# A change to a kernel

A Trainium2 kernel in Tile. Each change is traced through the code before it is run; then its result is given, and at the end why.

## The inputs

From the reference program:

~~~python
kernel_name = 'mk_gnn_preln_d4_gnn_r8_9b9afd'
~~~

The reference program's inputs, by name, type and shape:

~~~text
x: float32 [1250, 512]
src: int32 [20000]
dst: int32 [20000]
L0_gnn_W_l: float32 [512, 512]
L0_gnn_b_l: float32 [512]
L0_gnn_W_r: float32 [512, 512]
L0_gnn_gamma: float32 [512]
L0_gnn_beta: float32 [512]
L1_gnn_norm1_g: float32 [512]
L1_gnn_norm1_b: float32 [512]
L1_gnn_norm2_g: float32 [512]
L1_gnn_norm2_b: float32 [512]
L1_gnn_W_conv: float32 [512, 512]
L1_gnn_b_conv: float32 [512]
L1_gnn_Wq: float32 [512, 512]
L1_gnn_Wk: float32 [512, 512]
L1_gnn_Wv: float32 [512, 512]
L1_gnn_Wo: float32 [512, 512]
L1_gnn_proj: float32 [256, 64]
L2_gnn_Ws: float32 [8, 512, 64]
L2_gnn_Wb: float32 [8, 64]
L2_gnn_a_w: float32 [8, 128]
L2_gnn_a_b: float32 [8]
L3_gnn_W: float32 [512, 1536]
~~~

## The kernel

This version passes the check below. Parts that the changes do not touch are left out, as marked.

~~~python
from contextlib import ExitStack
import concourse.bass as bass
import concourse.tile as tile
from concourse import mybir
from concourse.masks import make_identity
from concourse._compat import with_exitstack
F32 = mybir.dt.float32
F32R = mybir.dt.float32r
F16 = mybir.dt.float16
BF16 = mybir.dt.bfloat16
I32 = mybir.dt.int32
AF = mybir.ActivationFunctionType
ALU = mybir.AluOpType
AX = mybir.AxisListType
PSUM = bass.MemoryType.PSUM
DRAM = bass.MemoryType.DRAM
N, D, E = 1250, 512, 20000
KD = D // 128
H, DH = 8, 64
VECS = ("b_l", "gamma", "beta", "n1g", "n1b", "n2g", "n2b", "b_conv")
NT = 10
TAIL = N - 9 * 128
NP = NT * 128
WN, NW = 10, 125
CAP, STEP = 256, 32
ROWS = (E - CAP) // STEP + 1
# ... lines 27 to 31 left out
STEEP = float(2.0 ** 100)
TINY = 1e-30
GS = 256.0
class Fast:
    def __init__(self, ctx, tc, a, dbg=None):
        self.ctx, self.tc, self.nc, self.a, self.dbg = ctx, tc, tc.nc, a, dbg
        nc = self.nc
        self.right = ctx.enter_context(ExitStack())
        self.wpool = self.right.enter_context(tc.tile_pool(name="wts", bufs=1, side="right"))
        self.cpool = self.right.enter_context(ExitStack())
        cp = self.cpool.enter_context(tc.tile_pool(name="cnt", bufs=1, side="right"))
        self.C = cp.tile([128, NT, N], F16, name="fC")
        dram = ctx.enter_context(tc.tile_pool(name="dram", bufs=1, space=DRAM))
        self.Ld = dram.tile([128, NT, N], F32, name="fLd")
# ... lines 46 to 66 stand in the diff
        self.first = first
        self.eps = const.tile([128, 1], F32, name="feps")
        nc.vector.memset(self.eps, EPS)
        self.ones = const.tile([128, 128], F32, name="fones")
        nc.vector.memset(self.ones, 1.0)
        self.tiny = const.tile([128, 1], F32, name="ftiny")
        nc.vector.memset(self.tiny, 2.0 ** -60)
        self.flags = const.tile([128, 8], F32, name="flags")
        nc.vector.memset(self.flags, 0.0)
# ... lines 76 to 83 stand in the diff
    def load_x(self, b0, b1):
        rows = self.a["x"][: 9 * 128, :].rearrange("(b p) d -> p b d", p=128)
        self.nc.sync.dma_start(self.x[:, b0:b1, :], rows[:, b0:b1, :])
    def bank(self, ps, name):
        return ps.tile([128, 512], F32, tag="mm", name=name)
    def windows(self, pool, ps):
        nc = self.nc
        ff = pool.tile([1, ROWS], F32, name="first_f")
        nc.vector.tensor_copy(ff, self.first)
        one = pool.tile([128, 512], F32, name="one_row")
        nc.vector.memset(one, 1.0)
        lt = pool.tile([128, 512], F32, name="lt")
        cnt = pool.tile([128, 2], F32, name="cnt")
        for i, (c0, c1) in enumerate(((0, 512), (512, ROWS))):
            pf = self.bank(ps, f"pf_{i}")
            nc.tensor.matmul(pf[:NW, : c1 - c0], lhsT=self.ones[:1, :NW], rhs=ff[:, c0:c1], start=True, stop=True)
            nc.vector.scalar_tensor_tensor(lt[:NW, : c1 - c0], pf[:NW, : c1 - c0], self.low[:NW],
                                           one[:NW, : c1 - c0], op0=ALU.is_lt, op1=ALU.mult,
                                           accum_out=cnt[:NW, i : i + 1])
        nc.vector.tensor_scalar(cnt[:NW, 0:1], cnt[:NW, 0:1], cnt[:NW, 1:2], -1.0, op0=ALU.add, op1=ALU.add)
        nc.vector.tensor_scalar(cnt[:NW, 0:1], cnt[:NW, 0:1], 0.0, None, op0=ALU.max)
        idx = pool.tile([128, 1], I32, name="idx")
        nc.vector.tensor_copy(idx[:NW], cnt[:NW, 0:1])
        self.got = []
        for i, nm in enumerate(("dst", "src")):
            g = pool.tile([128, CAP], I32, name=f"got_{nm}")
            nc.gpsimd.indirect_dma_start(out=g[:NW], out_offset=None, in_=self.tabs[i],
                                         in_offset=bass.IndirectOffsetOnAxis(ap=idx[:NW, :1], axis=0))
            self.got.append(g)
    def codes(self, pool, keep, ps):
        nc = self.nc
# ... lines 115 to 122 stand in the diff
        valid = pool.tile([128, 1], F32, name="valid")
        nc.vector.memset(valid, 0.0)
        nc.vector.scalar_tensor_tensor(ok[:NW], rel[:NW], float(WN), ok[:NW], op0=ALU.is_lt, op1=ALU.mult,
                                       accum_out=valid[:NW])
        nc.vector.tensor_scalar(hi[:NW], src[:NW], 7, None, op0=ALU.arith_shift_right)
# ... lines 128 to 133 stand in the diff
                                           accum_out=deg[:NW, r : r + 1])
        rd = pool.tile([128, 2, WN], F32, name="rd")
        nc.vector.tensor_scalar(rd[:NW, 0, :], deg[:NW], 1.0, GS, op0=ALU.max, op1=ALU.mult)
# ... lines 137 to 157 stand in the diff
        nc.gpsimd.iota(ids, pattern=[[1, 128], [0, 4]], base=0, channel_multiplier=0,
                       allow_small_or_imprecise_dtypes=True)
        flat = codes.rearrange("p c w j -> p c (w j)")
        NG = (NW + 1) * 2 // 4
        for g0 in range(0, NG, 5):
            ng = min(5, NG - g0)
            oh = []
            for i, w in ((0, NT * WN), (1, 128)):
                t = pool.tile([128, 5, w, 4], F16, tag=f"oh{i}", name=f"oh{i}_{g0}", bufs=2)
# ... lines 167 to 169 left out
                oh.append(t)
            for w0 in range(g0 * 2, min(g0 * 2 + 10, NW), 5):
                pc = self.bank(ps, f"pc_{w0}")[:, : NT * 5 * WN].rearrange("p (a w r) -> p a w r", a=NT, w=5)
                for w in range(w0, w0 + 5):
                    for j in range(2):
                        c = 2 * w + j - 4 * g0
                        nc.tensor.matmul(pc[:, :, w - w0, :], lhsT=oh[1][:, c // 4, :, c % 4],
                                         rhs=oh[0][:, c // 4, :, c % 4].rearrange("p (a b) -> p a b", b=WN),
# ... lines 178 to 186 stand in the diff
    def degrees(self, pool):
        t = pool.tile([128, 2, N], F32, name="frdeg")
# ... lines 189 to 199 stand in the diff
                nc.vector.tensor_scalar(raw[:, k, :], raw[:, k, :], scale[:, k : k + 1], None, op0=ALU.mult)
        hi = self.wpool.tile([128, KD, D], F32R, tag=slots[0], name=f"{name}_hi")
# ... lines 202 to 208 stand in the diff
        for g0, g1 in groups:
            n = g1 - g0
            mv = self.stat.tile([128, n, 2], F32, tag="mv", name=f"mv_{tag}{g0}")
            for b in range(g0, g1):
                st = self.stat.tile([128, 6], F32, tag="bnst", name=f"bnst_{tag}{b}", bufs=4)
                nc.vector.bn_stats(st, x[:, b, :])
                nc.vector.bn_aggr(mv[:, b - g0, :], st)
            rs = self.stat.tile([128, n], F32, tag="lnrs", name=f"lnrs_{tag}{g0}")
# ... lines 217 to 220 left out
            for b in range(g0, g1):
                h = pool.tile([128, D], F32, tag="hb", name=f"h_{tag}{b}", bufs=2)
                nc.scalar.activation(h, x[:, b, :], AF.Relu, scale=rs[:, b - g0 : b - g0 + 1],
                                     bias=nb[:, b - g0 : b - g0 + 1])
                yield b, h
    def transposed(self, h, b, hT, ps, tag):
        nc = self.nc
        pt = self.bank(ps, f"pt_{tag}{b}").rearrange("p (k n) -> p k n", k=KD)
        for k in range(KD):
            nc.tensor.transpose(pt[:, k, :], h[:, k * 128 : (k + 1) * 128], self.ident)
        c = slice(b * 128, (b + 1) * 128)
        nc.scalar.copy(hT[0][:, :, c], pt)
        nc.vector.tensor_sub(hT[1][:, :, c], pt, hT[0][:, :, c].bitcast(F32))
    def project(self, hT, b, w, ps, name):
        pp = self.bank(ps, name)
        c = slice(b * 128, (b + 1) * 128)
        n = 0
        for k in range(KD):
            for i, j in ((0, 0), (0, 1), (1, 0)):
                self.nc.tensor.matmul(pp, lhsT=hT[i][:, k, c], rhs=w[j][:, k, :], start=(n == 0),
                                      stop=(n == 3 * KD - 1))
                n += 1
        return pp
    def projectT(self, hT, w, f, ps, name, m=128):
        for c0, c1 in COLS:
            pp = self.bank(ps, f"{name}_{c0}")[:m, : c1 - c0]
# ... lines 247 to 253 left out
    def split16(self, pg, g, b, flag, name):
        nc = self.nc
        nc.scalar.mul(g[0][:, b, :], pg, GS)
        nc.vector.scalar_tensor_tensor(g[1][:, b, :], pg, GS, g[0][:, b, :], op0=ALU.mult, op1=ALU.subtract)
        junk = self.stat.tile([128, D], BF16, tag="junk", name=f"junk_{name}{b}")
        nc.scalar.activation(junk, pg, AF.Square, accum_out=flag[:, b : b + 1])
    def in_range(self, sq, i, scale):
        nc = self.nc
        m = self.stat.tile([128, 1], F32, tag="mxsq", name=f"mxsq_{i}")
        nc.vector.tensor_reduce(m, sq, AX.X, ALU.add)
        nc.vector.tensor_scalar(m, m, (65000.0 / scale) ** 2, None, op0=ALU.is_le)
        nc.vector.tensor_scalar(self.flags[:, i : i + 1], m, -1.0, 1.0, op0=ALU.mult, op1=ALU.add)
    def aggregate(self, g, f, ps, name):
        for c0, c1 in COLS:
            pa = self.bank(ps, f"{name}_{c0}")[:, : c1 - c0]
# ... lines 269 to 275 left out
    def stats(self, y, c, st):
        self.nc.vector.bn_stats(st[:, c, :], y[:, COLS[c][0] : COLS[c][1]])
    def new_stats(self, name):
        return self.stat.tile([128, 3, 6], F32, tag="bst", name=f"bst_{name}", bufs=6)
    def norm(self, st, name, gamma, beta, sc=None, sh=None):
        nc = self.nc
        mv = self.stat.tile([128, 2], F32, tag="bmv", name=f"bmv_{name}")
        nc.vector.bn_aggr(mv, st)
        if sc is None:
            sc = self.stat.tile([128, 1], F32, tag="bsc", name=f"bsc_{name}", bufs=8)
            sh = self.stat.tile([128, 1], F32, tag="bsh", name=f"bsh_{name}", bufs=8)
        nc.scalar.activation(sc, mv[:, 1:2], AF.Sqrt, bias=self.eps)
        nc.vector.reciprocal(sc, sc)
        nc.vector.tensor_mul(sc, sc, gamma)
        nc.vector.scalar_tensor_tensor(sh, mv[:, 0:1], sc, beta, op0=ALU.mult, op1=ALU.subtract)
        nc.vector.tensor_scalar(sh, sh, -1.0, None, op0=ALU.mult)
        return sc, sh
    def add_transposed(self, y, f, ps, name, func, sc, sh):
        nc = self.nc
        for c, (c0, c1) in enumerate(COLS):
            nc.scalar.activation(y[:, c0:c1], y[:, c0:c1], func, scale=sc, bias=sh)
            b0, b1 = 4 * c, min(4 * c + 4, NT)
            pz = self.bank(ps, f"{name}_{c}").rearrange("p (b n) -> p b n", b=4)
            for b in range(b0, b1):
                nc.tensor.transpose(pz[:, b - b0, :], y[:, b * 128 : (b + 1) * 128], self.ident)
            xf = self.x[:, b0:b1, f * 128 : (f + 1) * 128]
            nc.vector.tensor_add(xf, xf, pz[:, : b1 - b0, :])
    def layers01(self):
        tc, nc, a = self.tc, self.nc, self.a
        col = self.cols
        with ExitStack() as left, ExitStack() as right:
            def pool(stack, name, side="left", **kw):
                return stack.enter_context(tc.tile_pool(name=name, side=side, **kw))
            ps = pool(left, "ps01", bufs=8, space=PSUM)
            lp = pool(left, "l01", bufs=1)
            g = [lp.tile([128, NT, D], F16, name=f"g{i}") for i in range(2)]
            y = lp.tile([128, KD, NP], F32, name="yT")
            nc.gpsimd.memset(y[:, :, N:], 0.0)
            sq = lp.tile([128, 2, NT], F32, name="sq01")
            hp = pool(right, "hTp", side="right", bufs=1)
            hT = [hp.tile([128, KD, NP], F32R, name=f"hT{i}") for i in range(2)]
            def rows0(b):
                pg = self.project(hT, b, wl, ps, f"pg0_{b}")
# ... lines 319 to 325 stand in the diff
                        nc.gpsimd.tensor_add(self.x[:, b, :], self.x[:, b, :], h)
                        if b == 1:
# ... lines 328 to 338 stand in the diff
                        rows0(b)
                    for f in range(KD):
                        for c0, c1, pp in self.projectT(hT, wr, f, ps, f"pr_{f}"):
# ... lines 342 to 357 stand in the diff
                        if got is None:
                            continue
                        c0, c1, pa = got
                        t = tp.tile([128, 512], F32, tag="t", name=f"t0_{f}_{c0}")[:, : c1 - c0]
# ... lines 362 to 377 stand in the diff
            wk, wq, wv = (self.load_w(a[n], n, t) for n, t in (("Wk", "C"), ("Wq", "D"), ("Wv", "E")))
            ap = pool(left, "att", bufs=1)
            att = Attention(self, ap, y)
            sts = [self.new_stats(f"l1a{k}") for k in range(KD)]
            with tc.tile_pool(name="hbp1", bufs=1) as hbp:
                for b, h in self.layernorm_relu("l1", hbp):
                    self.transposed(h, b, hT, ps, "l1")
                    c = slice(b * 128, (b + 1) * 128)
                    nc.gpsimd.tensor_add(y[:, :, c], hT[0][:, :, c].bitcast(F32), hT[1][:, :, c].bitcast(F32))
                    if b in (5, 9):
# ... lines 388 to 394 stand in the diff
                self.stats(y[:, k, :], 2, sts[k])
                self.norm(sts[k], f"l1a{k}", col["n1g"][:, k : k + 1], col["n1b"][:, k : k + 1],
                          sc[:, k : k + 1], sh[:, k : k + 1])
            for i in range(7, 10):
                att.project(ps, wq, wk, wv, i)
            pcw = self.bank(ps, "pcw")
            for f in range(KD):
                for k in range(KD):
                    nc.tensor.matmul(pcw[:, f : f + 1], lhsT=wc_raw[:, k, f * 128 : (f + 1) * 128],
                                     rhs=sh[:, k : k + 1], start=(k == 0), stop=(k == KD - 1))
            cw = up.tile([128, KD], F32, name="cw")
            nc.vector.tensor_copy(cw, pcw[:, :KD])
            wc = self.split_w(wc_raw, "wconv", "AC", scale=sc)
            wo = self.load_w(a["Wo"], "Wo", "D")
            side = att.rest(ps, self, wo)
            for b in range(NT):
                pg = self.project(hT, b, wc, ps, f"pg1_{b}")
                self.split16(pg, g, b, sq[:, 1, :], "g1")
                for _ in range(3):
                    next(side, None)
            right.close()
            with tc.tile_pool(name="tmp1", bufs=2, side="right") as tp:
                def norm1(f):
                    at, st = att.outT[:, f, :], self.new_stats(f"l1b{f}")
                    nc.vector.tensor_add(y[:, f, :256], y[:, f, :256], at)
# ... lines 420 to 428 stand in the diff
                        for _ in range(2 if f == 0 else 1):
                            if not done and next(side, "end") == "end":
                                done = True
                                nc.sync.dma_start(self.x, self.xd)
                        if got is None:
                            continue
                        c0, c1, pa = got
                        n = c1 - c0
                        t = tp.tile([128, 512], F32, tag="t", name=f"t1_{f}_{c0}")[:, :n]
                        u = tp.tile([128, 512], F32, tag="u", name=f"u1_{f}_{c0}")[:, :n]
                        nc.vector.tensor_scalar(u, has[:, c0:c1], cw[:, f : f + 1], col["b_conv"][:, f : f + 1],
                                                op0=ALU.mult, op1=ALU.add)
                        nc.vector.tensor_mul(t, pa, rdeg[:, c0:c1])
# ... lines 442 to 453 stand in the diff
        tc, nc, a = self.tc, self.nc, self.a
        with ExitStack() as left:
            def pool(name, stack=left, **kw):
                return stack.enter_context(tc.tile_pool(name=name, **kw))
            gp = pool("gat", bufs=1)
            wx = gp.tile([128, NT, H, DH + 1], F32, name="wx")
            nc.gpsimd.memset(wx[:, :, :, DH:], 1.0)
            prow = [gp.tile([128, N], F32, name=f"prow{i}") for i in range(2)]
            pq = gp.tile([128, NT, 2, H], F32, name="pq")
            e1, e2, rho, bq = (gp.tile([128, NT, H], F32, name=n) for n in ("e1", "e2", "rho", "bq"))
            sel = gp.tile([H, H, 128], F32R, name="sel")
            nc.vector.tensor_copy(sel, self.ident[:H, :H, None].to_broadcast([H, H, 128]))
            rows = [gp.tile([64, N], F32R, name=f"prows{i}") for i in range(2)]
            def sources(hd, b0=0, b1=NT):
                if b0 == 0:
                    us[hd] = ([up.tile([128, NT, 2, DH + 1], F16, tag=f"u{i}", name=f"u{i}_{hd}") for i in range(2)],
                              [up.tile([128, NT, DH + 1], F16, tag=f"n{i}", name=f"n{i}_{hd}") for i in range(2)])
# ... lines 471 to 473 left out
                for i, e in enumerate((e1, e2)):
                    nc.gpsimd.tensor_mul(t[:, b, i, :], wx[:, b, hd, :],
                                         e[:, b, hd : hd + 1].to_broadcast([128, b1 - b0, DH + 1]))
                nc.scalar.copy(f[0][:, b], t[:, b])
# ... lines 478 to 480 left out
            def destination(hd, c, pool, tag):
# ... lines 482 to 486 left out
                nc.scalar.copy(prow[hd % 2][:, c0:c1], pb[:, : c1 - c0])
            us = {}
            up = pool("gu", bufs=2)
            with ExitStack() as inner:
# ... lines 491 to 493 left out
                ws_raw = self.load_w(a["WsR"], "ws", "A")
                other = self.wpool.tile([128, KD, D], F32, tag="E", name="rows_g")
                arow = [other[:, i, :] for i in range(2)]
                wb = t0.tile([128, D], F32, name="wbrow")
                for t, v in zip(arow + [wb], (a["a_l"], a["a_r"], a["Wb"])):
                    nc.sync.dma_start(t, bass.AP(tensor=v.tensor, offset=v.offset, ap=[[0, 128], [1, D]]))
# ... lines 500 to 503 left out
                nc.vector.tensor_reduce(bias, small[:, :DH], AX.X, ALU.add)
# ... lines 505 to 507 left out
                for k in range(KD):
                    for i in range(2):
                        d = other[:, 2 + i, :]
                        nc.gpsimd.tensor_mul(d, ws_raw[:, k, :], arow[i])
                        nc.vector.tensor_reduce(wa[:, k, 32 * i : 32 * i + H],
                                                d.rearrange("p (h e) -> p h e", h=H), AX.X, ALU.add)
# ... lines 514 to 517 left out
                ws = self.split_w(ws_raw, "ws", "CB")
                hT = [t0.tile([128, KD, NP], F32R, name=f"hT2{i}") for i in range(2)]
                sq = t0.tile([128, NT], F32, name="sq2")
                def rows2(b):
                    pw = self.project(hT, b, ws, ps, f"pwx_{b}")
                    nc.vector.tensor_add(wx[:, b, :, :DH], pw.rearrange("p (h e) -> p h e", h=H),
                                         wb.rearrange("p (h e) -> p h e", h=H))
                    junk = self.stat.tile([128, D], BF16, tag="junk", name=f"junk_wx{b}")
                    nc.scalar.activation(junk.rearrange("p (h e) -> p h e", h=H), wx[:, b, :, :DH], AF.Square,
# ... lines 527 to 545 left out
                for b0 in (0, 8):
                    nb = min(8, NT - b0)
                    pt = self.bank(ps, f"pqt{b0}").rearrange("p (b r) -> p b r", b=8)
# ... lines 549 to 576 left out
            tp = pool("g1", bufs=2)
# ... lines 578 to 653 left out
    def layer3(self, out):
        tc, nc, a = self.tc, self.nc, self.a
        with ExitStack() as left:
            def pool(name, stack=left, **kw):
                return stack.enter_context(tc.tile_pool(name=name, **kw))
# ... lines 659 to 668 left out
            with ExitStack() as inner:
                hp = pool("hTp3", inner, bufs=1, side="right")
# ... lines 671 to 673 left out
                def rows3(b):
                    pv = self.project(hT, b, self.w3v, ps, f"pv3_{b}")
# ... lines 676 to 683 left out
                for f in range(KD):
                    for c0, c1, pp in self.projectT(hT, self.w3q, f, ps, f"pq3_{f}"):
                        for i in range(2):
                            r, o = slice(i * 64, i * 64 + 64), slice((1 - i) * 64, (1 - i) * 64 + 64)
                            hi = qs[r, 2 * f + i, c0:c1]
# ... lines 689 to 693 left out
                for f in range(KD):
                    for c0, c1, pp in self.projectT(hT, w, f, ps, f"pk3_{f}"):
                        for i in range(2):
                            r = slice(i * 64, i * 64 + 64)
                            hi = khh[r, 2 * f + i, c0:c1]
# ... lines 699 to 706 left out
            tp = pool("l3t", bufs=2)
# ... lines 708 to 711 left out
            X, Y = NX * 128, NT - NX
# ... lines 713 to 715 left out
            lc, dens, xs, accs, ets, eys = {}, {}, {}, {}, {}, {}
            def block(i):
                lc[i] = tp.tile([128, N], F32, tag="lc", name=f"lc_{i}")
# ... lines 719 to 722 left out
            def scores(n, i, hd):
                hp, r, c = hd // 2, slice((hd % 2) * 64, (hd % 2) * 64 + 64), slice(i * 128, (i + 1) * 128)
# ... lines 725 to 741 left out
            def flip(n):
                e = es[n % 4]
                pt = ps_t.tile([128, Y, 128], F32, tag="t", name=f"pt3_{n}")
                for b in range(Y):
                    nc.tensor.transpose(pt[:, b, :], e[:, X + b * 128 : X + (b + 1) * 128], self.ident)
                y = eys[n] = tp.tile([128, 2, Y, 128], F16, tag="ey", name=f"ey_{n}", bufs=6)
                nc.vector.tensor_copy(y[:, 0], pt)
                nc.vector.tensor_sub(y[:, 1], pt, y[:, 0])
            def values(n, i, hd):
                et, ey = ets.pop(n), eys.pop(n)
# ... lines 752 to 754 left out
                for k, b in enumerate([*range(NX, NT), *range(NX)]):
                    w, bb = (et, b) if b < NX else (ey, b - NX)
                    for j, (u, z) in enumerate(((0, 0), (0, 1), (1, 0))):
                        nc.tensor.matmul(o, lhsT=w[:, u, bb, :], rhs=v[z][:, b, c], start=(k == 0 and j == 0),
                                         stop=(k == NT - 1 and j == 2))
                if hd == H - 1:
                    den, pa = dens.pop(i), accs.pop(i)
                    nc.vector.tensor_scalar(den, den, TINY, GS, op0=ALU.max, op1=ALU.mult)
                    nc.vector.reciprocal(den, den)
                    r = tp.tile([128, H, DH], F32, tag="r3", name=f"r3_{i}")
                    nc.vector.tensor_mul(r, pa, den[:, :, None].to_broadcast([128, H, DH]))
                    r = r.rearrange("p h e -> p (h e)")
                    nc.gpsimd.tensor_add(r, r, xs.pop(i))
                    n = TAIL if i == NT - 1 else 128
# ... lines 769 to 783 left out
    def verdict(self):
        tc, nc = self.tc, self.nc
        m = self.const.tile([128, 1], F32, name="anyflag")
        nc.vector.tensor_reduce(m, self.flags, AX.X, ALU.add)
        with tc.tile_pool(name="psv", bufs=1, space=PSUM) as ps:
            p = ps.tile([1, 1], F32, name="pflag")
            nc.tensor.matmul(p, lhsT=m, rhs=self.ones[:, :1], start=True, stop=True)
            f = self.const.tile([1, 1], I32, name="iflag")
            nc.vector.tensor_copy(f, p)
        return nc.values_load(f, min_val=0, max_val=1024)
def fast_stack(tc, a, out):
    with ExitStack() as ctx:
        f = Fast(ctx, tc, a)
# ... lines 797 to 800 left out
class Attention:
# ... lines 802 to 814 left out
        nc.vector.memset(self.va[:, :, :, DH:], 1.0)
        self.outT = pool.tile([128, KD, 256], F32, name="outT")
    def project(self, ps, wq, wk, wv, step):
        nc, hT = self.nc, self.hT
        if step < 8:
            w, t, n = ((wk, self.tk, "k"), (wq, self.tq, "q"))[step // 4]
            hp = step % 4
            pq = ps.tile([128, 512], F32, tag="mm", name=f"p{n}_{hp}")[:, :256]
# ... lines 823 to 829 stand in the diff
            for k in range(KD):
                nc.tensor.matmul(pv, lhsT=hT[:, k, j * 128 : (j + 1) * 128], rhs=wv[:, k, :],
                                 start=(k == 0), stop=(k == KD - 1))
            nc.scalar.copy(self.va[:, j, :, :DH], pv.rearrange("p (h e) -> p h e", h=H))
    def rest(self, ps, fast, wo):
        nc, f = self.nc, self.f
        pool = self.pool
        uk = fast.x[:, :8, :].rearrange("p h (j m) -> p h j m", j=2)
        attn = fast.x[:, 8:, :]
        phis = fast.wpool.tile([128, 4, 2, 256], F32, tag="B", name="phis")
        other = fast.wpool.tile([128, 2, 1024], F32, tag="E", name="attscratch")
# ... lines 841 to 844 left out
        for n, t in (("k", self.tk), ("q", self.tq)):
# ... lines 846 to 849 left out
            for hp in range(KD):
                for j in range(2):
                    nc.tensor.matmul(pdg[:, j, 2 * hp : 2 * hp + 2], lhsT=sq[:, hp, j * 128 : (j + 1) * 128],
# ... lines 853 to 865 left out
        def phi(u, bias, name):
# ... lines 867 to 870 left out
            nc.vector.tensor_scalar(o, o, 1.0 / 16.0, KEPS, op0=ALU.mult, op1=ALU.add)
            return o
        km = one([128, H, 2], "km")
        for hd in range(H):
            pu = features(self.tk, hd, f"puk_{hd}")
            nc.scalar.copy(uk[:, hd, :, :], pu)
# ... lines 877 to 890 left out
        nc.tensor.transpose(pk, km[:, :, 0], f.ident)
# ... lines 892 to 894 left out
        nc.vector.tensor_scalar(kdiag, f.ident[:H, :H], kmx, None, op0=ALU.mult)
        yield
        pkb = ps.tile([128, H], F32, tag="mm", name="pkb")
        nc.tensor.matmul(pkb, lhsT=f.ones[:H, :], rhs=kdiag, start=True, stop=True)
# ... lines 899 to 935 left out
        for k in range(KD):
            pt = ps.tile([128, 2, 128], F32, tag="mm", name=f"paT_{k}")
# ... lines 938 to 952 left out
MAXN, MF = 256, 256
# ... lines 954 to 956 left out
def gnn_stack(ctx: ExitStack, tc: tile.TileContext, a, out: bass.AP):
    nc = tc.nc
    const = ctx.enter_context(tc.tile_pool(name="const", bufs=1))
    vecs = ctx.enter_context(tc.tile_pool(name="vecs", bufs=5))
    wpool = ctx.enter_context(tc.tile_pool(name="wpool", bufs=3))
    stat = ctx.enter_context(tc.tile_pool(name="stat", bufs=2))
# ... lines 963 to 970 left out
    ident = const.tile([128, 128], F32, name="ident")
    make_identity(nc, ident)
    ones = const.tile([128, 128], F32, name="ones")
# ... lines 974 to 978 left out
    C = const.tile([P, NB, N], F32, name="C")
    rdeg = const.tile([P, NB], F32, name="rdeg")
    has = const.tile([P, NB], F32, name="has")
    def load_w(w, name):
        t = wpool.tile([128, KD, D], F32, tag="w", name=name)
        nc.sync.dma_start(t, w.rearrange("(k p) e -> p k e", p=128))
        return t
# ... lines 986 to 988 left out
        nc.scalar.dma_start(t, bass.AP(tensor=v.tensor, offset=v.offset, ap=[[0, P], [1, n]]))
# ... lines 990 to 993 left out
    def layernorm_relu(dst, tag):
        mv = stat.tile([P, NB, 2], F32, tag="mv", name=f"mv_{tag}")
        for b in range(NB):
            st = stat.tile([P, 6], F32, tag="bnst", name=f"bnst_{tag}{b}", bufs=4)
# ... lines 998 to 1007 left out
    def transpose_block(o, b, hT, psum, tag):
        pt = psum.tile([128, KD, 128], F32, tag="mm", name=f"pt_{tag}{b}")
# ... lines 1010 to 1012 left out
    def center_batch(y, get, scr, psum, gamma, tag):
# ... lines 1014 to 1018 left out
        pv = psum.tile([P, D], F32, tag="mm", name=f"pv_{tag}")
# ... lines 1020 to 1025 left out
        nc.scalar.activation(g, pv, AF.Sqrt, bias=eps[:P], scale=1.0 / N)
# ... lines 1027 to 1038 left out
    def project(hT, cols, w, psum, name, tag="mm"):
        pp = psum.tile([P, D], F32, tag=tag, name=name)
        for k in range(KD):
            nc.tensor.matmul(pp, lhsT=hT[:, k, cols], rhs=w[:, k, :], start=(k == 0), stop=(k == KD - 1))
        return pp
    def nodes(b):
        return slice(b * P, (b + 1) * P)
    wr = load_w(a["W_rT"], "wr")
    wl = load_w(a["W_lT"], "wl")
    b_l = load_row(a["b_l"], "b_l")
    gamma = load_row(a["gamma"], "gamma")
    beta = load_row(a["beta"], "beta")
    with tc.tile_pool(name="oh", bufs=12) as ohp, tc.tile_pool(name="idx", bufs=1) as idxp, \
            tc.tile_pool(name="ps_c", bufs=2, space=PSUM) as ps_c:
# ... lines 1053 to 1076 left out
    with tc.tile_pool(name="act", bufs=3) as act, tc.tile_pool(name="scr", bufs=2) as scr, \
            tc.tile_pool(name="ps1", bufs=5, space=PSUM) as ps1:
# ... lines 1079 to 1087 left out
        nc.vector.tensor_scalar(has, pd, 1.0, None, op0=ALU.min)
# ... lines 1089 to 1098 left out
        wq = load_w(a["Wq"], "wq")
# ... lines 1100 to 1105 left out
        wk = load_w(a["Wk"], "wk")
# ... lines 1107 to 1114 left out
        n2g, n2b = load_row(a["n2g"], "n2g"), load_row(a["n2b"], "n2b")
# ... lines 1116 to 1143 left out
    with tc.tile_pool(name="gat", bufs=1) as gat, tc.tile_pool(name="gdram", bufs=1, space=DRAM) as gdram:
# ... lines 1145 to 1165 left out
        with tc.tile_pool(name="g0", bufs=2) as g0, tc.tile_pool(name="ps20", bufs=3, space=PSUM) as ps2:
# ... lines 1167 to 1179 left out
        with tc.tile_pool(name="g1", bufs=2) as g1, tc.tile_pool(name="ps2", bufs=2, space=PSUM) as ps2:
# ... lines 1181 to 1185 left out
            for b in range(NB):
# ... lines 1187 to 1195 left out
                for hd in range(H):
                    junk = g1.tile([P, N], F32, tag="junk", name=f"junk_{b}_{hd}")
# ... lines 1198 to 1209 left out
        with tc.tile_pool(name="g2", bufs=2) as g2, tc.tile_pool(name="ps3", bufs=2, space=PSUM) as ps3:
# ... lines 1211 to 1244 left out
            todo = None
            for hd in range(H):
                if hd + 1 < H:
                    load_rb(hd + 1)
                for s in range(NB):
# ... lines 1250 to 1252 left out
                    todo = hd, s
            weights(*todo)
    with tc.tile_pool(name="l3", bufs=1) as l3:
# ... lines 1256 to 1258 left out
        with tc.tile_pool(name="l3a", bufs=2) as l3a, tc.tile_pool(name="ps4", bufs=2, space=PSUM) as ps4:
# ... lines 1260 to 1262 left out
            for b, o in layernorm_relu(hblk3, "l3"):
                transpose_block(o, b, hT, ps4, "l3")
                pv = project(hT, nodes(b), w3[2], ps4, f"pv3_{b}")
                nc.vector.tensor_copy(v[:, b, :], pv)
            for w, t, sc in ((w3[0], qT, float(DH) ** -0.5), (w3[1], kT, 1.0)):
                for hp in range(H // 2):
                    pq = ps4.tile([128, 1536], F32, tag="big", name=f"pqk_{hp}")
# ... lines 1270 to 1275 left out
        with tc.tile_pool(name="l3b", bufs=2) as l3b, \
                tc.tile_pool(name="ps_s", bufs=1, space=PSUM) as ps_s, \
                tc.tile_pool(name="ps_t", bufs=3, space=PSUM) as ps_t, \
                tc.tile_pool(name="ps_o", bufs=2, space=PSUM) as ps_o:
# ... lines 1280 to 1337 left out
def attention(tc, a, h, y, room, wq, wk, load_w, ident, ones, half, project, ps1):
    nc = tc.nc
    NT = MAXN // 128
    sc = float(DH) ** -0.25
    with tc.tile_pool(name="att", bufs=1) as att, tc.tile_pool(name="att2", bufs=2) as att2:
# ... lines 1343 to 1383 left out
        wv = load_w(a["Wv"], "wv")
# ... lines 1385 to 1498 left out
~~~

## The check

Each version is built for the chip and then run in the instruction-level simulator with its race detector on. The run must end, and the outputs must be finite and agree with the reference within bounds. A version can fail by a data race, a semaphore race, a deadlock, NaN or inf, wrong values, a read of memory that it has not written, or a refusal by the build. The simulator fills memory that was never written with NaN and refuses most reads of bytes that still belong to an earlier tile. Tile gives a tile its slot at its first write; tiles of one tag take their slots in the order in which the code first writes them, while other ready work may be reordered; a deadlock over slots is found when the kernel is built. The race detector takes semaphore waits and drains, with what follows from them, as order. Queue order serves between TensorE's matmuls and transposes, except in the row-tile case below; on another engine it does not order a compute instruction's write after an earlier compute instruction's read, whatever the distance. It also counts as data races, when nothing orders them, two engines on one PSUM bank and 32-partition quadrant, reads included; two matmuls from different row tiles of one tiling mode into one bank and quadrant; and two Pool instructions in which different Q7 cores both read or both write the same 16 partitions, the cores being counted from each operand's start partition. A wait on an engine's compute instruction covers its earlier compute instructions. Most reads of SBUF or PSUM bytes last written under another tensor's name are refused, padding included.

## Change 1, to the kernel above

~~~diff
--- before.py
+++ after.py
@@ -46,21 +46,25 @@
         self.xd = dram.tile([128, NT, D], F32, name="fxd")
         self.degd = dram.tile([2, NW, WN], F32, name="fdegd")
         self.tabs = [dram.tile([ROWS, CAP], I32, name=f"tab_{n}") for n in ("dst", "src")]
-        self.const = const = ctx.enter_context(tc.tile_pool(name="const", bufs=1))
+        const = self.const = ctx.enter_context(tc.tile_pool(name="const", bufs=1))
         self.stat = ctx.enter_context(tc.tile_pool(name="stat", bufs=2))
         self.x = x = const.tile([128, NT, D], F32, name="fx")
+        self.ident = const.tile([128, 128], F32, name="fident")
+        make_identity(nc, self.ident)
         first = self.wpool.tile([1, ROWS], I32, tag="E", name="first_i")
         cols = const.tile([128, 8, KD], F32, name="cols")
         v, q = a["dst"], nc.sync
+        self.load_x(0, 1)
+        self.load_x(1, 2)
+        self.load_x(2, 5)
+        self.wl_raw = self.load_w(a["W_lT"], "wl", "A", 2)
+        self.load_x(5, 7)
+        self.load_x(7, 9)
+        nc.vector.memset(x[96:, 9, :], 0.0)
+        q.dma_start(x[:TAIL, 9, :], a["x"][9 * 128 :, :])
         q.dma_start(first, bass.AP(tensor=v.tensor, offset=v.offset, ap=[[0, 1], [STEP, ROWS]]))
-        self.load_x(0, 2)
-        self.wl_raw = self.load_w(a["W_lT"], "wl", "A")
-        self.load_x(2, 5)
         for t, n in zip(self.tabs, ("dst", "src")):
             q.dma_start(t, bass.AP(tensor=a[n].tensor, offset=a[n].offset, ap=[[STEP, ROWS], [1, CAP]]))
-        self.load_x(5, 9)
-        nc.vector.memset(x[96:, 9, :], 0.0)
-        q.dma_start(x[:TAIL, 9, :], a["x"][9 * 128 :, :])
         self.wr_raw = self.load_w(a["W_rT"], "wr", "B")
         q.dma_start(cols, a["cols"])
         self.cols = {n: cols[:, i, :] for i, n in enumerate(VECS)}
@@ -76,8 +80,6 @@
         self.low = const.tile([128, 1], F32, name="low")
         nc.gpsimd.iota(self.low, pattern=[[0, 1]], base=0, channel_multiplier=WN,
                        allow_small_or_imprecise_dtypes=True)
-        self.ident = const.tile([128, 128], F32, name="fident")
-        make_identity(nc, self.ident)
     def dump(self, name, ap):
         if self.dbg and name in self.dbg:
             self.nc.sync.dma_start(self.dbg[name], ap)
@@ -115,8 +117,9 @@
         dst, src = self.got
         def wide(name, dt=F32):
             return pool.tile([128, CAP], dt, name=name)
-        rel, ok, hi, lo = wide("rel"), wide("ok"), wide("hi", I32), wide("lo", I32)
-        lof, hif, junk = wide("lof"), wide("hif"), wide("junkw")
+        rel, ok = (keep.tile([128, CAP], F32, name=n) for n in ("rel", "ok"))
+        hi, lo = wide("hi", I32), wide("lo", I32)
+        lof, hif = wide("lof"), wide("hif")
         nc.vector.tensor_copy(rel[:NW], dst[:NW])
         nc.vector.tensor_scalar(rel[:NW], rel[:NW], self.low[:NW], None, op0=ALU.subtract)
         nc.vector.tensor_scalar(ok[:NW], rel[:NW], 0.0, None, op0=ALU.is_ge)
@@ -128,6 +131,27 @@
         nc.vector.tensor_scalar(lo[:NW], src[:NW], 127, None, op0=ALU.bitwise_and)
         nc.vector.tensor_copy(lof[:NW], lo[:NW])
         nc.vector.tensor_copy(hif[:NW], hi[:NW])
+        self.edges = rel, ok
+        code, off = wide("code"), wide("off")
+        nc.vector.scalar_tensor_tensor(code[:NW], hif[:NW], float(WN), rel[:NW], op0=ALU.mult, op1=ALU.add)
+        nc.vector.tensor_scalar(off[:NW], ok[:NW], -1.0, 8192.0, op0=ALU.add, op1=ALU.mult)
+        nc.vector.tensor_add(code[:NW], code[:NW], off[:NW])
+        codes = keep.tile([128, 2, NW + 1, 2], F16, name="codes")
+        nc.vector.memset(codes[:, :, NW:, :], -1.0)
+        pt = self.bank(ps, "pcodes").rearrange("p (i j w) -> p i j w", i=2, j=2)
+        for i, t in enumerate((code, lof)):
+            for j in range(2):
+                nc.tensor.transpose(pt[:, i, j, :NW], t[:NW, j * 128 : (j + 1) * 128], self.ident[:NW, :NW])
+        for i in range(2):
+            nc.scalar.copy(codes[:, i, :NW, :].rearrange("p w j -> p j w"), pt[:, i, :, :NW])
+        pv = self.bank(ps, "pvalid")
+        nc.tensor.matmul(pv[:, :1], lhsT=self.ones, rhs=valid, start=True, stop=True)
+        nc.vector.tensor_scalar(self.flags[:, 0:1], pv[:, :1], float(E), None, op0=ALU.not_equal)
+        return codes
+    def count_degrees(self, pool):
+        nc = self.nc
+        rel, ok = self.edges
+        junk = pool.tile([128, CAP], F32, name="junkw")
         deg = pool.tile([128, WN], F32, name="deg")
         for r in range(WN):
             nc.vector.scalar_tensor_tensor(junk[:NW], rel[:NW], float(r), ok[:NW], op0=ALU.is_equal, op1=ALU.mult,
@@ -137,21 +161,6 @@
         nc.vector.reciprocal(rd[:NW, 0, :], rd[:NW, 0, :])
         nc.vector.tensor_scalar(rd[:NW, 1, :], deg[:NW], 1.0, None, op0=ALU.min)
         nc.sync.dma_start(self.degd.rearrange("i w r -> w i r"), rd[:NW])
-        nc.vector.scalar_tensor_tensor(rel[:NW], hif[:NW], float(WN), rel[:NW], op0=ALU.mult, op1=ALU.add)
-        nc.vector.tensor_scalar(ok[:NW], ok[:NW], -1.0, 8192.0, op0=ALU.add, op1=ALU.mult)
-        nc.vector.tensor_add(rel[:NW], rel[:NW], ok[:NW])
-        codes = keep.tile([128, 2, NW + 1, 2], F16, name="codes")
-        nc.vector.memset(codes[:, :, NW:, :], -1.0)
-        pt = self.bank(ps, "pcodes").rearrange("p (i j w) -> p i j w", i=2, j=2)
-        for i, t in enumerate((rel, lof)):
-            for j in range(2):
-                nc.tensor.transpose(pt[:, i, j, :NW], t[:NW, j * 128 : (j + 1) * 128], self.ident[:NW, :NW])
-        for i in range(2):
-            nc.scalar.copy(codes[:, i, :NW, :].rearrange("p w j -> p j w"), pt[:, i, :, :NW])
-        pv = self.bank(ps, "pvalid")
-        nc.tensor.matmul(pv[:, :1], lhsT=self.ones, rhs=valid, start=True, stop=True)
-        nc.vector.tensor_scalar(self.flags[:, 0:1], pv[:, :1], float(E), None, op0=ALU.not_equal)
-        return codes
     def counts(self, pool, ps, codes):
         nc = self.nc
         ids = pool.tile([128, 128, 4], F16, name="ids")
@@ -178,9 +187,9 @@
                                          start=(j == 0), stop=(j == 1))
                 nc.scalar.copy(self.C[:, :, w0 * WN : (w0 + 5) * WN].rearrange("p a (w r) -> p a w r", r=WN), pc)
                 yield
-    def log_counts(self, s, pool):
+    def log_counts(self, s, pool, tag="lc", bufs=3):
         nc = self.nc
-        t = pool.tile([128, N], F32, tag="lc", name=f"lc_{s}", bufs=3)
+        t = pool.tile([128, N], F32, tag=tag, name=f"lc_{s}", bufs=bufs)
         nc.scalar.activation(t, self.C[:, s, :], AF.Ln, bias=self.tiny)
         nc.vector.scalar_tensor_tensor(t, t, 2.0 ** 90, t, op0=ALU.mult, op1=ALU.min)
         nc.sync.dma_start(self.Ld[:, s, :], t)
@@ -189,11 +198,13 @@
         d = self.degd
         self.nc.sync.dma_start(t, bass.AP(tensor=d.tensor, offset=d.offset, ap=[[0, 128], [N, 2], [1, N]]))
         return t[:, 0, :], t[:, 1, :]
-    def load_w(self, w, name, slot):
+    def load_w(self, w, name, slot, pieces=1):
         t = self.wpool.tile([128, KD, D], F32, tag=slot, name=name)
-        self.nc.sync.dma_start(t, w.rearrange("(k p) e -> p k e", p=128))
+        w, n = w.rearrange("(k p) e -> p k e", p=128), KD // pieces
+        for k in range(0, KD, n):
+            self.nc.sync.dma_start(t[:, k : k + n, :], w[:, k : k + n, :])
         return t
-    def split_w(self, raw, name, slots, scale=None):
+    def split_w(self, raw, name, slots, scale=None, eng=None):
         nc = self.nc
         if scale is not None:
             for k in range(KD):
@@ -202,7 +213,7 @@
         lo = self.wpool.tile([128, KD, D], F32R, tag=slots[1], name=f"{name}_lo")
         for k in range(0, KD, 2):
             nc.scalar.copy(hi[:, k : k + 2, :], raw[:, k : k + 2, :])
-            nc.vector.tensor_sub(lo[:, k : k + 2, :], raw[:, k : k + 2, :], hi[:, k : k + 2, :].bitcast(F32))
+            (eng or nc.vector).tensor_sub(lo[:, k : k + 2, :], raw[:, k : k + 2, :], hi[:, k : k + 2, :].bitcast(F32))
         return hi, lo
     def layernorm_relu(self, tag, pool, groups=((0, 1), (1, 2), (2, 4), (4, 6), (6, 8), (8, 10))):
         nc, x = self.nc, self.x
@@ -319,7 +330,6 @@
                 self.split16(pg, g, b, sq[:, 0, :], "g0")
             with tc.tile_pool(name="hbp", bufs=1) as hbp:
                 with tc.tile_pool(name="cw", bufs=1) as cw:
-                    self.windows(cw, ps)
                     wl = None
                     for b, h in self.layernorm_relu("l0", hbp):
                         self.transposed(h, b, hT, ps, "l0")
@@ -328,11 +338,13 @@
                             wl = self.split_w(self.wl_raw, "wl", "CD")
                         if b >= 2:
                             rows0(b - 2)
-                        if b == 5:
+                        if b == 3:
+                            self.windows(cw, ps)
+                        if b == 6:
                             codes = self.codes(cw, lp, ps)
                 with tc.tile_pool(name="cb", bufs=1) as cb:
                     cnt = self.counts(cb, ps, codes)
-                    wr = self.split_w(self.wr_raw, "wr", "EA")
+                    wr = self.split_w(self.wr_raw, "wr", "EA", eng=nc.gpsimd)
                     for b in (8, 9):
                         next(cnt)
                         next(cnt)
@@ -342,16 +354,19 @@
                             nc.scalar.activation(y[:, f, c0:c1], pp, AF.Identity, bias=col["b_l"][:, f : f + 1])
                             next(cnt, None)
                             next(cnt, None)
+                        if f == 0:
+                            self.count_degrees(cb)
                     for _ in cnt:
                         pass
             up = pool(left, "up", bufs=1)
             rdeg, has = self.degrees(up)
             with tc.tile_pool(name="tmp0", bufs=2) as tp:
-                def finish0(f, st):
-                    sc, sh = self.norm(st, f"l0{f}", col["gamma"][:, f : f + 1], col["beta"][:, f : f + 1])
-                    self.add_transposed(y[:, f, :], f, ps, f"pz0_{f}", AF.Relu, sc, sh)
-                logs = iter(range(NT))
-                todo = None
+                sts, norms = {}, {}
+                def norm0(f):
+                    norms[f] = self.norm(sts.pop(f), f"l0{f}", col["gamma"][:, f : f + 1], col["beta"][:, f : f + 1])
+                def add0(f):
+                    self.add_transposed(y[:, f, :], f, ps, f"pz0_{f}", AF.Relu, *norms.pop(f))
+                logs = list(range(NT))
                 for f in range(KD):
                     st = self.new_stats(f"l0{f}")
                     for got in self.aggregate(g, f, ps, f"pa0_{f}"):
@@ -362,16 +377,15 @@
                         nc.vector.tensor_mul(t, pa, rdeg[:, c0:c1])
                         nc.vector.tensor_add(y[:, f, c0:c1], y[:, f, c0:c1], t)
                         self.stats(y[:, f, :], c0 // 512, st)
-                        if c0 == 0 and todo is not None:
-                            finish0(*todo)
-                        if f < KD - 1:
-                            for s in [next(logs, None)]:
-                                if s is not None:
-                                    self.log_counts(s, tp)
-                    todo = f, st
-                for s in logs:
-                    self.log_counts(s, tp)
-                finish0(*todo)
+                        if c0 == 0 and f > 0:
+                            norm0(f - 1)
+                        if c0 == 512 and f > 0:
+                            add0(f - 1)
+                        if c0 == 512 and f < KD - 1:
+                            self.log_counts(logs.pop(), tp)
+                    sts[f] = st
+                norm0(KD - 1)
+                add0(KD - 1)
                 self.in_range(sq[:, 0, :], 1, GS)
             self.dump("x1", self.x)
             wc_raw = self.load_w(a["W_conv"], "wconv", "B")
@@ -388,7 +402,9 @@
                         for k in range(KD):
                             self.stats(y[:, k, :], b // 5 - 1 if b == 5 else 1, sts[k])
                     if b >= 3:
-                        att.project(ps, wq, wk, wv, b - 3)
+                        ins = att.project(ps, wq, wk, wv, b - 3)
+                        with tc.issue_after(ins.ins):
+                            self.log_counts(logs.pop(), self.wpool, "A", 1)
                 nc.sync.dma_start(self.xd, self.x)
             sc, sh = up.tile([128, KD], F32, name="sc1"), up.tile([128, KD], F32, name="sh1")
             for k in range(KD):
@@ -420,9 +436,11 @@
                     nc.vector.tensor_scalar(y[:, f, 256:N], y[:, f, 256:N], at[:, 255:256], None, op0=ALU.add)
                     for c in range(3):
                         self.stats(y[:, f, :], c, st)
-                    sc, sh = self.norm(st, f"l1b{f}", col["n2g"][:, f : f + 1], col["n2b"][:, f : f + 1])
+                    norms[f] = self.norm(st, f"l1b{f}", col["n2g"][:, f : f + 1], col["n2b"][:, f : f + 1])
+                def add1(f):
+                    sc, sh = norms.pop(f)
                     self.add_transposed(y[:, f, :], f, ps, f"pz1_{f}", AF.Identity, sc, sh)
-                todo = []
+                todo, norms = [], {}
                 done = False
                 for f in range(KD):
                     for got in self.aggregate(g, f, ps, f"pa1_{f}"):
@@ -442,12 +460,17 @@
                         nc.vector.tensor_add(t, t, u)
                         nc.vector.scalar_tensor_tensor(y[:, f, c0:c1], t, 0.0, y[:, f, c0:c1],
                                                        op0=ALU.max, op1=ALU.add)
+                        if norms:
+                            add1(next(iter(norms)))
                         if done and todo:
                             norm1(todo.pop(0))
                     todo.append(f)
                 assert done
+                for f in norms.copy():
+                    add1(f)
                 for f in todo:
                     norm1(f)
+                    add1(f)
                 self.in_range(sq[:, 1, :], 2, GS)
             self.dump("x2", self.x)
     def layer2(self):
@@ -823,7 +846,7 @@
             for k in range(KD):
                 nc.tensor.matmul(pq, lhsT=w[:, k, hp * 128 : (hp + 1) * 128], rhs=hT[:, k, :256],
                                  start=(k == 0), stop=(k == KD - 1))
-            nc.scalar.mul(t[:, hp, :], pq, float(DH) ** -0.25)
+            return nc.scalar.mul(t[:, hp, :], pq, float(DH) ** -0.25)
         else:
             j = step - 8
             pv = ps.tile([128, D], F32, tag="mm", name=f"pva_{j}")
~~~

### Trace

1. Hunks in order.
   - Setup: `ident` and `make_identity` move first; `load_x` is cut finer; W_lT goes in two DMAs; `first` and the tables are loaded later.
   - `codes`: `rel`, `ok` go to `keep` (`lp`); new `code`, `off`; the degree part becomes `count_degrees(cb)`, run after f == 0 of `projectT`.
   - `log_counts`: gains `tag`, `bufs`. `load_w`: `pieces`. `split_w`: `eng`.
   - Layer 0: `windows` at b == 3, `codes` at b == 6, wr's lo part on GpSimd.
   - Aggregation 0: `finish0` becomes `norm0`, `add0`; only some logs run there.
   - Layer 1: remaining logs go into wpool tag "A" under `issue_after`; `norm1` is split into `norm1`, `add1`; `Attention.project` returns its ACT instruction.

2. Setup names. `self.load_x(0, 1)` needs `self.x`, `self.a`, `self.nc`; all are assigned above it. `load_w(..., 2)`: n = 4 // 2 = 2, so k = 0, 2 covers [0:2] and [2:4]. With pieces=1, n = 4, one DMA. Blocks of x: 0–1, 1–2, 2–5, 5–7, 7–9 and the tail row block 9, so all ten are filled. Partitions 96 and 97 of block 9 get a memset and then the DMA, an overlap that Tile orders as a write after a write. `make_identity` needs only its own tile.

3. Is `first` alive until `windows` at b == 3? It has tag "E". The next "E" tile is `wr_hi`, first written by `split_w(self.wr_raw, "wr", "EA", ...)` after the layernorm loop. `nc.vector.tensor_copy(ff, self.first)` comes before it in the code. The gathers read `self.tabs`, DRAM tiles written in `__init__`. `self.got` lies in `cw`, and `codes` runs at b == 6, inside `cw`. Order b = 3 then 6 holds.

4. Are values in `codes` the same? Before: rel = 10·hi + rel in place, ok = (ok − 1)·8192, rel += ok. Now `code` and `off` hold these, and rel and ok keep their earlier values. All rows used are `[:NW]`, all written first; the transposes read `t[:NW, ...]`. `pt` takes 2·2·128 = 512 fp32, one bank. `self.ident` exists. `lo`, `hi`, `lof`, `hif` are still made by `wide`, and `junk` no longer occurs in this function.

5. `count_degrees`: does it read the right bytes? `self.edges = rel, ok` is set after the statement that folds `is_lt` into `ok`; nothing later writes either. They belong to `lp`, which lives through layers01. For r = 0 to 9, `accum_out=deg[:NW, r : r + 1]` fills every column of `deg` before `rd` reads it. The DMA writes `degd` in full, [2, 125, 10]. `self.degrees(up)` follows in the code after `cb` closes, and its read of the DRAM tile is a dependency that Tile tracks. The handmade AP uses `d.tensor`, as it did before, so the same tracking applies.

6. `eng=nc.gpsimd`: legal? raw, hi and lo are all SBUF tiles, so the rule against GpSimd on PSUM, which the Trainium skill's PSUM page gives, is not touched. All operands start at partition 0, so core k keeps partitions 16k to 16k+15 on both sides, and no cross-core Pool conflict arises with the `x` additions. Output dtype F32R on GpSimd is new here; the Trainium skill does not say that this engine is barred from it, and the result is a plain fp32 difference whose rounding touches only the small lo term. This stays a modest doubt.

7. Tag "A" by order of first writes: wl_raw, wr_lo, seven lc tiles, wconv_hi. wr_lo's last reader is `projectT`, before layer 1. An lc tile needs 1250·4 = 5000 B, the slot 8192 B. Its readers are DVE and the DMA, neither waiting on wconv_hi. `split_w(wc_raw, "wconv", "AC", scale=sc)` stands after the loop. No cycle over this slot.

8. Log count: `logs = list(range(NT))`, ten entries. At c0 == 512 with f = 0, 1, 2: pops 9, 8, 7. Does c0 == 512 occur? `c0 // 512` indexes three stats chunks, the first at 0; a bank holds at most 512 columns, so the second start cannot exceed 512, and to yield index 1 it cannot be less. Then b = 3..9 gives seven pops: 6 down to 0. Total ten; every `Ld` slice is written.

9. Is `ins` ever None? Steps are b − 3 = 0..6, all < 8, so the branch `return nc.scalar.mul(...)` is taken each time. Steps 7, 8, 9 come later, their result unused. `issue_after` puts the Ln activation behind that ACT instruction on the same engine; the mul depends on matmuls of hT and wk or wq, none of which depends on an lc tile of the same trip. Slot wait of lc(next) is on an earlier DMA of Ld, not on later ACT work. The edge runs forward only. `.ins` on the returned object cannot be confirmed from printed lines.

10. Is `self.C` still alive there? `cpool` is entered in `__init__`, and all layers01 lines are printed or in the diff; no close of it stands among them. `right.close()` closes only `hTp`. C's writer generator is exhausted by `for _ in cnt`.

11. Aggregation 0 trips. f = 0: no norm; `sts[0] = st`. f = 1: c0 == 0 runs `norm0(0)`, c0 == 512 runs `add0(0)`. f = 3: the same for 2; after the loop `norm0(3)`, `add0(3)`. Stats for all three chunks of f − 1 were issued before `norm0(f - 1)`. At most two `bst` tiles are open in a ring of 6, and one sc/sh pair in a ring of 8. Banks: pa is read before the three pz tiles come, in eight slots.

12. Layer 1 closures. `todo, norms = [], {}` rebinds the name that `norm0`/`add0` close over, but both are finished. `sts` is likewise rebound after its last pop. `norm1` runs only if `done`, after `nc.sync.dma_start(self.x, self.xd)`, so `add1`'s addition to x follows the restore. One norm, then one add on the next chunk. At the end `norms.copy()` is iterated while `add1` pops the original, which is safe; the remaining todo gets norm and add in turn. Each f is added exactly once, and y[:, f] is not written between its norm and its add.

13. Space. Layer 0 with `cb`: x 20480, wpool 40960, C 25000, lp about 44096 (g 20480, y 20480, codes 1008, rel and ok 2048, sq 80), hT 40960, hbp 4096, cb 19264 + 1144, about 196000 B plus a few KiB of const and stat, under about 208 KiB. In `tmp0`: 171496 + up 10000 + 19096, about 200600 plus the same few KiB. Layer 1 grows by 2 KiB over the passing code, but the attention pool's lines 802 to 814 are left out, so that total cannot be formed.

14. Weighing. No fault appears on the printed lines. The riskiest new access is the lc tiles in wpool "A" beside wconv; it is closed by `wc = self.split_w(wc_raw, "wconv", "AC", scale=sc)` standing after the last pop. Remaining doubts are space in layer 1, the F32R output on GpSimd and `.ins` on the returned object, all pointing to a build refusal. The forecast is that the version passes.

Verdict before the run: it passes the check (chance of passing: 82 in 100).

### Result

The version passed the check.

## Why change 1 passed

A near version produced NaN or inf:

~~~text
NonfiniteError: fLd_64 has 160000 nan elements, 100%
~~~

From that version to this one (the hunks that bear on the fault; 5 others are left out):

~~~diff
--- before.py
+++ after.py
@@ -187,7 +188,7 @@
                 nc.scalar.copy(self.C[:, :, w0 * WN : (w0 + 5) * WN].rearrange("p a (w r) -> p a w r", r=WN), pc)
                 yield
-    def log_counts(self, s, pool):
+    def log_counts(self, s, pool, tag="lc", bufs=3):
         nc = self.nc
-        t = pool.tile([128, N], F32, tag="lc", name=f"lc_{s}", bufs=3)
+        t = pool.tile([128, N], F32, tag=tag, name=f"lc_{s}", bufs=bufs)
         nc.scalar.activation(t, self.C[:, s, :], AF.Ln, bias=self.tiny)
         nc.vector.scalar_tensor_tensor(t, t, 2.0 ** 90, t, op0=ALU.mult, op1=ALU.min)
@@ -360,9 +362,10 @@
             rdeg, has = self.degrees(up)
             with tc.tile_pool(name="tmp0", bufs=2) as tp:
-                def finish0(f, st):
-                    sc, sh = self.norm(st, f"l0{f}", col["gamma"][:, f : f + 1], col["beta"][:, f : f + 1])
-                    self.add_transposed(y[:, f, :], f, ps, f"pz0_{f}", AF.Relu, sc, sh)
-                logs = iter(range(NT))
-                todo = None
+                sts, norms = {}, {}
+                def norm0(f):
+                    norms[f] = self.norm(sts.pop(f), f"l0{f}", col["gamma"][:, f : f + 1], col["beta"][:, f : f + 1])
+                def add0(f):
+                    self.add_transposed(y[:, f, :], f, ps, f"pz0_{f}", AF.Relu, *norms.pop(f))
+                logs = list(range(NT))
                 for f in range(KD):
                     st = self.new_stats(f"l0{f}")
@@ -375,12 +378,13 @@
                         nc.vector.tensor_add(y[:, f, c0:c1], y[:, f, c0:c1], t)
                         self.stats(y[:, f, :], c0 // 512, st)
-                        if c0 == 0 and todo is not None:
-                            finish0(*todo)
-                        if f < KD - 1:
-                            for s in [next(logs, None)]:
-                                if s is not None:
-                                    self.log_counts(s, tp)
-                    todo = f, st
-                finish0(*todo)
+                        if c0 == 0 and f > 0:
+                            norm0(f - 1)
+                        if c0 == 512 and f > 0:
+                            add0(f - 1)
+                        if c0 == 512 and f < KD - 1:
+                            self.log_counts(logs.pop(), tp)
+                    sts[f] = st
+                norm0(KD - 1)
+                add0(KD - 1)
                 self.in_range(sq[:, 0, :], 1, GS)
             self.dump("x1", self.x)
@@ -399,5 +403,7 @@
                             self.stats(y[:, k, :], b // 5 - 1 if b == 5 else 1, sts[k])
                     if b >= 3:
-                        att.project(ps, wq, wk, wv, b - 3)
+                        ins = att.project(ps, wq, wk, wv, b - 3)
+                        with tc.issue_after(ins.ins):
+                            self.log_counts(logs.pop(), self.wpool, "A", 1)
                 nc.sync.dma_start(self.xd, self.x)
             sc, sh = up.tile([128, KD], F32, name="sc1"), up.tile([128, KD], F32, name="sh1")
@@ -841,5 +847,5 @@
                 nc.tensor.matmul(pq, lhsT=w[:, k, hp * 128 : (hp + 1) * 128], rhs=hT[:, k, :256],
                                  start=(k == 0), stop=(k == KD - 1))
-            nc.scalar.mul(t[:, hp, :], pq, float(DH) ** -0.25)
+            return nc.scalar.mul(t[:, hp, :], pq, float(DH) ** -0.25)
         else:
             j = step - 8
~~~

The place where this could most easily have broken is the write of `self.Ld`, ten slices made by ten calls of `log_counts`. In the near version `logs = iter(range(NT))` was advanced once per chunk for `f < KD - 1`: 3 column groups (the stats tile is `[128, 3, 6]`) times 3 values of f, so 9 calls, s = 0 to 8. The loop `for s in logs: self.log_counts(s, tp)`, which in the kernel before the change took the rest, is absent there. Slice 9 was never written. One slice is 128 × 1250 = 160000 elements, exactly the message's count, and the name `fLd_64` points to `fLd`. The message names no reading instruction; likely it is layer 3's load of `lc_{i}`, whose deciding lines are left out.

Here `logs = list(range(NT))` is popped at `c0 == 512` for f = 0, 1, 2 (slices 9, 8, 7). Then `self.log_counts(logs.pop(), self.wpool, "A", 1)` runs for b = 3 to 9 (slices 6 to 0): 3 + 7 = 10. The deciding rule, that memory never written holds NaN in the simulator, comes from the stated check and fits the message.

The trace in hindsight. Step 8 decided it: it counted three pops and seven pops against ten entries and closed with every `Ld` slice written, the very count that the near version misses by one. The byte sums of step 13 recount to 196000 and about 200600. The pass settles, for the simulator and the build, the doubts left open: whether `ins.ins` exists (step 9), the F32R output on GpSimd (step 6), and layer 1's space (step 13), which rested on left-out lines 802 to 814. Chip behaviour of the F32R write is not run.

To carry over. When a change spreads a fixed set of writes over several loops, or drops a final loop that took the remainder, count the calls by hand against the number of slices read later.
